# Query-row expansion in the edge loop run two batches ahead, in alternating halves of the quad PSUM banks

A Trainium2 kernel in raw Bass, reviewed for correctness before it was run.

## The reference

~~~python
import numpy as np
import jax
import jax.numpy as jnp
def _softmax(x, axis=-1):
    return jax.nn.softmax(x, axis=axis)
def _gelu(x):
    return jax.nn.gelu(x, approximate=True)
def _silu(x):
    return jax.nn.silu(x)
def _sigmoid(x):
    return jax.nn.sigmoid(x)
def _layernorm(x, axis=-1, eps=1e-05):
    m = jnp.mean(x, axis=axis, keepdims=True)
    v = jnp.var(x, axis=axis, keepdims=True)
    return (x - m) / jnp.sqrt(v + eps)
def _scatter_add(tgt, idx, src, axis=0):
    return tgt.at[idx].add(src)
def _segment_sum(src, seg, n):
    return jax.ops.segment_sum(src, seg, n)
kernel_name = 'mk_gnn_resnorm_d1_gnn_r8_697fc6'
def setup_inputs(seed: int=0):
    np.random.seed(seed)
    _w = jnp.asarray
    def _rec_inputs():
        import jax
        import jax.numpy as jnp
        _gk = jax.random.key(seed)
        x = -0.0003713 + 1 * jax.random.normal(jax.random.fold_in(_gk, 1), (6250, 256), jnp.float32)
        src = jax.random.randint(jax.random.fold_in(_gk, 2), (100000,), 0, 6250, jnp.int32)
        dst = jax.random.randint(jax.random.fold_in(_gk, 3), (100000,), 0, 6250, jnp.int32)
        _o = jnp.argsort(dst, stable=True)
        src = src[_o]
        dst = dst[_o]
        return (x, src, dst)
    x, src, dst = _rec_inputs()
    def _L0_gnn_setup():
        import jax, jax.numpy as jnp
        import numpy as np
        import math
        N_NODES = 6250
        N_EDGES = 200000
        C = 256
        H = 8
        HD = C // H
        def _layernorm(x, g, b, eps=1e-05):
            mu = jnp.mean(x, axis=-1, keepdims=True)
            var = jnp.mean(jnp.square(x - mu), axis=-1, keepdims=True)
            return (x - mu) * jax.lax.rsqrt(var + eps) * g + b
        key = jax.random.key(seed)
        ks = jax.random.split(key, 16)
        s = 0.02
        d = {'feat': jax.random.normal(ks[0], (N_NODES, C), jnp.float32), 'edge_src': jax.random.randint(ks[1], (N_EDGES,), 0, N_NODES), 'edge_dst': jax.random.randint(ks[2], (N_EDGES,), 0, N_NODES), 'Wq': jax.random.normal(ks[3], (C, C), jnp.float32) * s, 'bq': jnp.zeros((C,), jnp.float32), 'Wk': jax.random.normal(ks[4], (C, C), jnp.float32) * s, 'bk': jnp.zeros((C,), jnp.float32), 'Wv': jax.random.normal(ks[5], (C, C), jnp.float32) * s, 'bv': jnp.zeros((C,), jnp.float32), 'Wp': jax.random.normal(ks[6], (C, C), jnp.float32) * s, 'bp': jnp.zeros((C,), jnp.float32), 'ln_g': jnp.ones((C,), jnp.float32), 'ln_b': jnp.zeros((C,), jnp.float32), 'W1': jax.random.normal(ks[7], (4 * C, C), jnp.float32) * s, 'b1': jnp.zeros((4 * C,), jnp.float32), 'W2': jax.random.normal(ks[8], (C, 4 * C), jnp.float32) * s, 'b2': jnp.zeros((C,), jnp.float32)}
        return d
    _L0_gnn_all = _L0_gnn_setup()
    _L0_gnn_in = {k: v for k, v in _L0_gnn_all.items() if k in ('Wq', 'bq', 'Wk', 'bk', 'Wv', 'bv', 'Wp', 'bp', 'ln_g', 'ln_b', 'W1', 'b1', 'W2', 'b2')}
    del _L0_gnn_all
    return {'x': x, 'src': src, 'dst': dst, 'L0_gnn_Wq': _L0_gnn_in['Wq'], 'L0_gnn_bq': _L0_gnn_in['bq'], 'L0_gnn_Wk': _L0_gnn_in['Wk'], 'L0_gnn_bk': _L0_gnn_in['bk'], 'L0_gnn_Wv': _L0_gnn_in['Wv'], 'L0_gnn_bv': _L0_gnn_in['bv'], 'L0_gnn_Wp': _L0_gnn_in['Wp'], 'L0_gnn_bp': _L0_gnn_in['bp'], 'L0_gnn_ln_g': _L0_gnn_in['ln_g'], 'L0_gnn_ln_b': _L0_gnn_in['ln_b'], 'L0_gnn_W1': _L0_gnn_in['W1'], 'L0_gnn_b1': _L0_gnn_in['b1'], 'L0_gnn_W2': _L0_gnn_in['W2'], 'L0_gnn_b2': _L0_gnn_in['b2']}
def reference(x, src, dst, L0_gnn_Wq, L0_gnn_bq, L0_gnn_Wk, L0_gnn_bk, L0_gnn_Wv, L0_gnn_bv, L0_gnn_Wp, L0_gnn_bp, L0_gnn_ln_g, L0_gnn_ln_b, L0_gnn_W1, L0_gnn_b1, L0_gnn_W2, L0_gnn_b2):
    import jax
    import jax.numpy as jnp
    def _L0_gnn_ref(feat, edge_src, edge_dst, Wq, bq, Wk, bk, Wv, bv, Wp, bp, ln_g, ln_b, W1, b1, W2, b2):
        import jax, jax.numpy as jnp
        import numpy as np
        import math
        N_NODES = 6250
        N_EDGES = 200000
        C = 256
        H = 8
        HD = C // H
        def _layernorm(x, g, b, eps=1e-05):
            mu = jnp.mean(x, axis=-1, keepdims=True)
            var = jnp.mean(jnp.square(x - mu), axis=-1, keepdims=True)
            return (x - mu) * jax.lax.rsqrt(var + eps) * g + b
        n = feat.shape[0]
        q = (feat @ Wq.T + bq).reshape(n, H, HD)
        k = (feat @ Wk.T + bk).reshape(n, H, HD)
        v = (feat @ Wv.T + bv).reshape(n, H, HD)
        score = jnp.einsum('ehd,ehd->eh', q[edge_dst], k[edge_src])
        score = jnp.clip(score / math.sqrt(HD), -10.0, 10.0)
        smax = jax.ops.segment_max(score, edge_dst, num_segments=n)
        smax = jnp.where(jnp.isfinite(smax), smax, 0.0)
        ex = jnp.exp(score - smax[edge_dst])
        den = jax.ops.segment_sum(ex, edge_dst, num_segments=n)
        alpha = ex / den[edge_dst]
        wv = jax.ops.segment_sum(alpha[:, :, None] * v[edge_src], edge_dst, num_segments=n).reshape(n, C)
        y = wv @ Wp.T + bp
        x = feat + y
        h = _layernorm(x, ln_g, ln_b)
        h = jax.nn.gelu(h @ W1.T + b1, approximate=False) @ W2.T + b2
        return x + h
    x = _layernorm(x + _L0_gnn_ref(x, src, dst, L0_gnn_Wq, L0_gnn_bq, L0_gnn_Wk, L0_gnn_bk, L0_gnn_Wv, L0_gnn_bv, L0_gnn_Wp, L0_gnn_bp, L0_gnn_ln_g, L0_gnn_ln_b, L0_gnn_W1, L0_gnn_b1, L0_gnn_W2, L0_gnn_b2), axis=-1)
    return x
_drawn_inputs = setup_inputs
def setup_inputs(seed=0):
    import zlib
    import numpy as np
    out = dict(_drawn_inputs(seed))
    spreads = {'L0_gnn_bq': (0.0, 0.8),
     'L0_gnn_bk': (0.0, 0.8),
     'L0_gnn_bv': (0.0, 0.504),
     'L0_gnn_bp': (0.0, 0.1),
     'L0_gnn_ln_g': (1.0, 0.6),
     'L0_gnn_ln_b': (0.0, 0.8),
     'L0_gnn_b1': (0.0, 0.485),
     'L0_gnn_b2': (0.0, 0.1)}
    factors = {'L0_gnn_Wq': 8.0, 'L0_gnn_Wk': 8.0, 'L0_gnn_Wv': 4.196, 'L0_gnn_Wp': 2.694}
    for name, (base, spread) in spreads.items():
        noise = np.random.default_rng([zlib.crc32(name.encode()), seed]).standard_normal(out[name].shape)
        drawn = base * np.exp(spread * noise) if base else spread * noise
        out[name] = jnp.asarray(drawn.astype(out[name].dtype))
    for name, factor in factors.items():
        out[name] = (out[name] * factor).astype(out[name].dtype)
    return out
~~~

## The kernel before

This version passed the check below.

Parts that the change does not touch are left out, as marked.

~~~python
import concourse.bass as bass
from concourse import mybir
from contextlib import ExitStack
P = 128
C, H = 256, 8
HD = C // H
HIDDEN = 4 * C
KC = C // P
FC = HIDDEN // P
ACC = C + H
TILES = 4
SLOTS = 8
HALF_TURN = SLOTS // 2
HALF = 16
WIN = 32
WINDOW_STARTS = (0, 10, 25, 41)
PAIR_TILES = 2 * TILES
STORE_ROWS = 80
FIRST_OUT = WIN
CLIP = 10.0
SCALE = float(HD) ** -0.5
EPS = 1e-5
NORM_STEPS = 5 + 3 + 5 + 1
ROOT_MAGIC = float(0x5F3759DF)
NO_NODE = 1 << 20
SB = 2 * P
X_SLOTS = 5
ST_SLOTS = 4
EARLY_Q = 2
CHECK_FROM = 3
CHECK_STEPS = 13
BIAS_SPLIT = (14, 16, 18)
X_TILE = TILES - 1
X_COPIED = {5: 3, 7: 6}
EX_COL = 0
IOTA_COL = 2 * TILES * H
GENERAL_STEPS = 15 + FC + 2 * NORM_STEPS
def configure(nodes, edges):
# ... lines 39 to 41 left out
    NODES, EDGES = nodes, edges
    HALVES = -(-edges // (P * HALF))
    BATCHES = HALVES * HALF // TILES
    PAIRS = BATCHES // 2
    TURNS = -(-(BATCHES + 3) // SLOTS)
    LOOPED = max(TURNS - 7, 0) // 2
    LOOP_FROM = 6 if LOOPED else TURNS - 1
    X_TILES = [(turn, i) for turn in range(TURNS) for i in x_slots(turn)]
    EDGE_COLS = BATCHES * TILES
    FULL_TILES, REST = divmod(edges, P)
    UNITS = max(-(-(nodes + STORE_ROWS) // SB), EARLY_Q)
    Q_UNITS = EARLY_Q + TURNS - 1
    Q_CHECKED = (PAIRS - 2) // 4
    ROWS = UNITS * SB
    KV_HALVES = sum(kv_halves(u) for u in range(UNITS))
    SUPERBLOCKS = -(-nodes // SB)
    FIRST_ROWS = nodes - (SUPERBLOCKS - 1) * SB
    WINDOWS = -(-nodes // P)
    CHECKED = PAIRS // 4
    LAST_TILES = FULL_TILES - (PAIRS - 1) * PAIR_TILES
# ... lines 62 to 75 left out
def gnn_program(nc, xT, x, x_src, w_qkvT, b_kv, b_q, wpT, b_rows, ln_gb, w1T, b1, w2T, edge_src, edge_dst, edge_dstT,
                bases, out):
    f32, f32r, i32 = mybir.dt.float32, mybir.dt.float32r, mybir.dt.int32
    ALU, ACT, AX = mybir.AluOpType, mybir.ActivationFunctionType, mybir.AxisListType
    kv_dram = nc.dram_tensor("kv_rows", [KV_HALVES * P, 2 * C], f32).ap()
    q_dram = nc.dram_tensor("q_rows", [Q_UNITS * SB, C], f32).ap()
    agg_dram = nc.dram_tensor("agg_rows", [ROWS, ACC], f32).ap()
    ctx, early = ExitStack(), ExitStack()
    with ctx:
        def sb(name, shape, dt=f32, stack=ctx):
            return stack.enter_context(nc.sbuf_tensor(name, shape, dt))
        def sem(name):
            return ctx.enter_context(nc.semaphore(name))
# ... lines 89 to 165 left out
        quad = ctx.enter_context(nc.psum_tensor("quad", [P, 4, 512], f32))
        bank4 = ctx.enter_context(nc.psum_tensor("bank4", [P, 512], f32))
        bank5 = ctx.enter_context(nc.psum_tensor("bank5", [P, 512], f32))
        bank6 = ctx.enter_context(nc.psum_tensor("bank6", [P, 512], f32))
        bank7 = ctx.enter_context(nc.psum_tensor("bank7", [P, 512], f32))
# ... lines 171 to 397 left out
        def inverse_roots(tiles, step):
# ... lines 399 to 409 left out
            step(nc.vector.tensor_tensor(t, t, r, ALU.mult))
            step(nc.vector.scalar_tensor_tensor(y, t, 1.875, y, ALU.add, ALU.mult))
            step(nc.vector.scalar_tensor_tensor(shift, mv[:, tiles, 0:1], -1.0, y, ALU.mult, ALU.mult))
        def scale_rows(to, rows, first, tiles=range(2)):
            for a in tiles:
# ... lines 415 to 417 left out
        def norm_rows(to, rows, first):
            for a in range(2):
                last = nc.vector.tensor_scalar(to[:, a], rows[:, a], mv[:, first + a, 0:1],
                                               root[:, first + a, 0:1], ALU.subtract, ALU.mult)
            return last
        def node_rows(s, dram, rows):
# ... lines 424 to 437 left out
        def _(sp):
            def load_weight(t):
                ks, cols = weight_part(t)
                sp.dma_start(wqkv_in[:, ks, cols], w_qkvT.rearrange("(k p) n -> p k n", p=P)[:, ks, cols])\
                    .then_inc(s_w[t], 16)
            def load_unit(u):
# ... lines 444 to 447 left out
            def load_destination_rows(turn, t):
                cols = bass.ds(turn * (SLOTS * P) + t * (HALF_TURN * P), HALF_TURN * P)
                sp.dma_start(dst_rows[:, t], edge_dstT[:, cols]).then_inc(s_drow[t], 16)
            load_weight(0)
            load_unit(0)
# ... lines 453 to 487 left out
            def load_q_windows(p, slot):
# ... lines 489 to 491 left out
                for i in range(TILES):
                    sp.dma_start(qwin[WIN * i:WIN * (i + 1), slot], q_dram[bass.ds(base + WINDOW_STARTS[i], WIN), :])\
                        .then_inc(s_qwin[slot], 16)
            def load_next_rows(turn, t):
# ... lines 496 to 525 left out
            def load_weights(turn, i):
# ... lines 527 to 532 left out
                if (turn, i) in ((1, 3), (1, 5)):
                    fs = slice((i // 4) * FC // 2 * P, (i // 4 + 1) * FC // 2 * P)
                    sp.dma_start(w2_sb[:, (i // 4) * FC // 2 * C:(i // 4 + 1) * FC // 2 * C]
                                 .rearrange("p (k n) -> p k n", k=FC // 2),
# ... lines 537 to 561 left out
            def edges(turn, r, parity):
                for i in range(SLOTS):
                    n = SLOTS * turn + i
                    done = 4 * turn + i // 2 - 2
                    if i == 0 and exists(turn - 1, Q_UNITS - EARLY_Q):
# ... lines 567 to 605 left out
            def general():
                sp.sem_inc(g_turn, 1)
                def window(w):
                    sp.wait_ge(g_turn, w * (HALVES * HALF) + 1)
                    sp.sem_inc(s_gate_sp, 1)
                    sp.dma_start(qwin[:, 0], q_dram[bass.ds(w * P, P), :]).then_inc(g_q, 16)
                def group(n, g):
                    sp.wait_ge(g_turn, n * HALF + 1)
# ... lines 614 to 636 left out
        def _(pool):
# ... lines 638 to 672 left out
            def edges(turn, r, parity):
                for i in range(SLOTS):
                    n = SLOTS * turn + i
                    buffer = 2 * parity + i // 4
                    if not exists(n, BATCHES):
                        continue
                    if i % 4 == 0:
                        pool.wait_ge(s_src[buffer], 16 * (r + 1))
                    if exists(n - SLOTS, BATCHES):
                        pool.wait_ge(s_ev, n - SLOTS + 1)
                    pool.sem_inc(s_gate_pool, 1)
                    for t in range(X_TILE if i in x_slots(turn) else gathered(n)):
# ... lines 685 to 695 left out
            on_general(pool, general)
        @block.tensor
        def _(pe):
            def split_matmul(rows, terms):
                passes = [(l[i], r[j]) for i, j in ((0, 0), (0, 1), (1, 0)) for l, r in terms]
                for n, (lhsT, rhs) in enumerate(passes):
                    last = nc.tensor.matmul(rows, lhsT, rhs, start=(n == 0), stop=(n == len(passes) - 1))
                return last
            def first_rows(rows):
# ... lines 705 to 707 left out
                for k in range(KC):
                    pe.wait_ge(s_whi, k + 1)
                    nc.tensor.matmul(rows, x_hi[k], w_hi[k], start=(k == 0), stop=False)
                for k in range(KC):
                    pe.wait_ge(s_wlo, k + 1)
                    nc.tensor.matmul(rows, x_hi[k], w_lo[k], start=False, stop=False)
                pe.wait_ge(s_xlo, 1)
                for k in range(KC):
                    last = nc.tensor.matmul(rows, x_lo[k], w_hi[k], start=False, stop=(k == KC - 1))
                return last
            for u in range(UNITS):
                if u:
                    pe.wait_ge(s_xlo, u + 1)
                for a in range(kv_halves(u)):
                    n = 2 * u + a
                    if n >= 4:
                        pe.wait_ge(s_kvb, n - 3)
                    if n == 0:
                        first_rows(quad[:, 0, :]).then_inc(s_mm, 1)
                        continue
                    split_matmul(quad[:, n % 4, :], [(
                        [xT_parts[:, u % 2, part, k, a * P:(a + 1) * P] for part in range(2)],
                        [wqkv_sb[:, part, k, C:3 * C] for part in range(2)],
                    ) for k in range(KC)]).then_inc(s_mm, 1)
                if u >= EARLY_Q:
                    continue
                if u >= 2:
                    pe.wait_ge(s_qb, u - 1)
                if u == 0:
                    pe.wait_ge(s_whi, KC + 1)
                    pe.wait_ge(s_wlo, KC + 1)
                for a in range(2):
                    rows = (bank4, bank5)[u % 2][:, a * C:(a + 1) * C]
                    last = split_matmul(rows, [(
                        [xT_parts[:, u % 2, part, k, a * P:(a + 1) * P] for part in range(2)],
                        [wqkv_sb[:, part, k, 0:C] for part in range(2)],
                    ) for k in range(KC)])
                last.then_inc(s_qm, 1)
            def merge(p, slot):
                pe.wait_ge(s_stc, p + 1)
                pe.wait_ge(s_csel, p + 1)
                nc.tensor.matmul(bank4[:, 0:ACC], place[:, slot % 2], staged[:, slot % 2], start=True, stop=True)\
                    .then_inc(s_mrg, 1)
            def q_rows(n, slot, p, uses):
                pe.wait_ge(s_qwin[slot // 2], 64 * uses)
                pe.wait_ge(s_ohT, p + 1)
                if exists(n - 1, BATCHES):
                    pe.wait_ge(s_prod, n)
                cols = slice(slot % 2 * P, (slot % 2 + 1) * P)
                for i in range(TILES):
                    rows = slice(WIN * i, WIN * (i + 1))
                    last = nc.tensor.matmul(quad[:, i, 0:C], onehotT[rows, slot // 2, cols], qwin[rows, slot // 2],
                                            start=True, stop=True)
                last.then_inc(s_qe, 1)
            def sums(n, slot, p):
                pe.wait_ge(s_ev, n + 1)
                if slot % 2 == 0 and exists(p - 1, PAIRS):
                    pe.wait_ge(s_accc, p)
                for i in range(TILES):
                    last = nc.tensor.matmul(bank4[WIN * i:WIN * (i + 1), 0:ACC],
                                            onehot[:, slot // 2, TILES * (slot % 2) + i, :], ev[:, slot % 4, i],
                                            start=(slot % 2 == 0 and (i > 0 or not exists(p - 1, PAIRS))),
                                            stop=(slot % 2 == 1), skip_group_check=(i == 0))
                last.then_inc(s_part, 1)
            def project_q(turn):
                pe.wait_ge(f_xq, 16 * (turn + 1))
                if exists(turn - 3, SUPERBLOCKS):
                    pe.wait_ge(f_z, turn - 2)
                for a in range(2):
                    bias_matmul(bank6[:, a * C:(a + 1) * C], 6 * C)
                    for k in range(KC):
                        last = nc.tensor.matmul(bank6[:, a * C:(a + 1) * C], xq_sb[:, k, a * P:(a + 1) * P],
                                                wqkv_in[:, k, 0:C], start=False, stop=(k == KC - 1))
                last.then_inc(f_qm, 1)
            def transpose_x(turn, i):
                if exists(turn - 2, SUPERBLOCKS):
                    pe.wait_ge(f_ev, 4 * (turn - 1))
                k = x_index(turn, i)
                pe.wait_ge(s_xrow, k + 1)
                for j in range(KC):
                    last = nc.tensor.transpose(bank7[:, j * P:(j + 1) * P], distance[:, j * P:(j + 1) * P], ident[:])
                last.then_inc(s_xgT, 1)
            def project_x(turn, i):
                pe.wait_ge(s_xgTc, x_index(turn, i) + 1)
                bias_matmul(bank7[:], 4 * C)
                for j in range(KC):
                    last = nc.tensor.matmul(bank7[:], xgT[:, j], wqkv_in[:, j, C:3 * C], start=False, stop=(j == KC - 1))
                last.then_inc(s_xkvm, 1)
            def transpose_wv(s):
                pe.wait_ge(f_wv, s + 1)
                if exists(s + 1, Q_UNITS - EARLY_Q):
                    pe.wait_ge(f_qb, s + 2)
                if exists(s - 2, SUPERBLOCKS):
                    pe.wait_ge(f_z, s - 1)
                wv_transposes().then_inc(f_wvT, 1)
            def project_out(s):
                pe.wait_ge(f_wvTc, s + 1)
                if isinstance(s, int) and s == 0:
                    pe.wait_ge(s_wp, 16)
                out_projection().then_inc(f_y, 1)
            def transpose_h(s):
                pe.wait_ge(f_hn, s + 1)
                if exists(s - 1, SUPERBLOCKS):
                    pe.wait_ge(f_ev, 4 * s)
                h_transposes().then_inc(f_hTp, 1)
            def ffn1(s, pair):
                pe.wait_ge(f_hT, s + 1)
                if pair == 0 and isinstance(s, int) and s == 0:
                    pe.wait_ge(s_w1, 32)
                if pair > 0:
                    pe.wait_ge(f_ev, 4 * s + pair)
                ffn1_pair(pair).then_inc(f_f1, 1)
            def ffn2(s, part):
                if part == 0 and isinstance(s, int) and s == 0:
                    pe.wait_ge(s_w2, 32)
                if part == 0:
                    pe.wait_ge(f_gelu, s + 1)
                    if exists(s + 1, SUPERBLOCKS):
                        pe.wait_ge(f_x2, s + 2)
                    else:
                        pe.wait_ge(f_z, s)
                last = ffn2_part(F2_PARTS[part])
                if part == 2:
                    last.then_inc(f_f2, 1)
            def edges(turn, r, parity):
                for i in range(SLOTS):
                    n = SLOTS * turn + i
                    if exists(n + 1, BATCHES):
                        q_rows(n + 1, (i + 1) % SLOTS, 4 * turn + (i + 1) // 2, turn + (i + 1) // SLOTS + 1)
                    if i % 2 == 0 and exists(4 * turn + i // 2 - 2, PAIRS):
                        merge(4 * turn + i // 2 - 2, (i // 2 + 2) % 4)
                    if i != 5:
                        node_steps(turn, i)
                    if exists(n - 2, BATCHES):
                        sums(n - 2, (i - 2) % SLOTS, 4 * turn + (i - 2) // 2)
                    if i == 5:
                        node_steps(turn, i)
            def last_ffn1(s, pair, bank):
                pe.wait_ge(f_hT, s + 1)
                ffn1_pair(pair, quad[:, bank]).then_inc(f_f1, 1)
            def node_steps(turn, i):
                ends = isinstance(turn, int) and turn == TURNS - 1
                if i <= 3 and exists(turn - 2, SUPERBLOCKS):
                    ffn1(turn - 2, i)
                if i + 3 in x_slots(turn):
                    transpose_x(turn, i + 3)
                if i + 2 in x_slots(turn):
                    project_x(turn, i + 2)
                if i == 1 and exists(turn, Q_UNITS - EARLY_Q):
                    project_q(turn)
                if i == 3 and exists(turn - 1, SUPERBLOCKS):
                    transpose_wv(turn - 1)
                if i == 4 and exists(turn - 1, SUPERBLOCKS):
                    project_out(turn - 1)
                if i == 7 and not ends and exists(turn - 1, SUPERBLOCKS):
                    transpose_h(turn - 1)
                if i >= 5 and not ends and exists(turn - 2, SUPERBLOCKS):
                    ffn2(turn - 2, i - 5)
            pe.wait_ge(s_const, 9)
            pe.wait_ge(s_place, 2)
            pe.wait_ge(s_kvb, KV_HALVES)
            pe.wait_ge(s_qb, EARLY_Q)
            pe.wait_ge(s_chk, 8)
            nc.tensor.transpose(bank6[0:1, 0:P], margins[:, 4:5], ident[:]).then_inc(s_chkT, 1)
            pe.wait_ge(s_iota, 1)
            q_rows(0, 0, 0, 1)
            pe.wait_ge(s_bias, 2)
            pe.wait_ge(s_lo, 16)
            pe.wait_ge(s_chk, 11)
            turns(pe, edges)
            s = SUPERBLOCKS - 1
            pe.wait_ge(f_gelu, s - 1)
            pe.wait_ge(s_prod, BATCHES)
            ffn2_part(range(FC), quad[:, 1]).then_inc(f_f2, 1)
            pe.wait_ge(f_wv, s + 1)
            pe.wait_ge(s_accc, PAIRS)
            wv_transposes(bank4).then_inc(f_wvT, 1)
            transpose_h(s - 1)
            pe.wait_ge(f_x2, s)
            project_out(s)
            last_ffn1(s - 1, 0, 2)
            last_ffn1(s - 1, 1, 3)
            last_ffn1(s - 1, 2, 0)
            pe.wait_ge(f_z, s - 1)
            last_ffn1(s - 1, 3, 1)
            pe.wait_ge(f_tail, FC // 2)
            ffn2_part(range(FC // 2), bank4)
            pe.wait_ge(f_tail, FC)
            ffn2_part(range(FC // 2, FC), bank4).then_inc(f_f2, 1)
            pe.wait_ge(f_hn, s + 1)
            h_transposes().then_inc(f_hTp, 1)
            for pair in range(4):
                last_ffn1(s, pair, (2, 3, 0, 1)[pair])
            pe.wait_ge(s_ev, BATCHES)
            pe.wait_ge(f_x2, s + 1)
            for a, bank in enumerate((bank5, bank6)):
                rows = bank[:, 0:C]
                bias_matmul(rows, 2 * C)
                for f in range(FC):
                    if a == 0:
                        pe.wait_ge(f_tail, FC + f + 1)
                    done = nc.tensor.matmul(rows, hid[:, f, a * P:(a + 1) * P], w2_sb[:, f * C:(f + 1) * C],
                                            start=False, stop=(f == FC - 1))
                done.then_inc(f_f2, 1)
            def general():
                def tile(m, n, i):
                    pe.wait_ge(g_oh, m + 1)
                    nc.tensor.transpose(bank4[:, 0:P], g_onehot[:], ident[:]).then_inc(g_ohT, 1)
                    pe.wait_ge(g_ohTc, m + 1)
                    nc.tensor.matmul(quad[:, 0, 0:C], onehotT[:, 0, 0:P], qwin[:, 0], start=True, stop=True)\
                        .then_inc(g_qe, 1)
                    pe.wait_ge(g_ev, m + 1)
                    nc.tensor.matmul(bank5[:, 0:ACC], g_onehot[:], ev[:, 0, 0], start=True, stop=True)\
                        .then_inc(g_acc, 1)
                def window(w):
# ... lines 923 to 942 left out
        def _(act):
# ... lines 944 to 949 left out
            def weight_high(t):
                ks, cols = weight_part(t)
                act.wait_ge(s_w[t], 16)
                nc.scalar.activation(wqkv_sb[:, 0, ks, cols], wqkv_in[:, ks, cols], ACT.Copy).then_inc(s_whi, 1)
            weight_high(0)
            x_high(0)
# ... lines 956 to 962 left out
            def transposed_onehots(p, slot, uses):
# ... lines 964 to 969 left out
                if exists(p - 4, PAIRS):
                    act.wait_ge(s_qe, 2 * p - 6)
                nc.scalar.activation(onehotT[:, slot], distance[:], ACT.Relu, scale=-1.0, bias=one_col[:])                    .then_inc(s_ohT, 1)
            def exponent(n, slot):
                act.wait_ge(s_clip, n + 1)
                if exists(n - 1, BATCHES):
                    act.wait_ge(s_ev, n)
                if exists(n - 4, BATCHES):
                    act.wait_ge(s_part, n - 3)
                first = EX_COL + slot % 2 * TILES * H
# ... lines 980 to 1011 left out
            def copy_x_kv(turn, i):
                act.wait_ge(s_xkvm, x_index(turn, i) + 1)
                if exists(turn - 1, TURNS):
                    act.wait_ge(s_ev, SLOTS * (turn - 1) + i + 1)
                nc.scalar.activation(kv[:, i, X_TILE, :], bank7[:], ACT.Copy).then_inc(s_xkv, 1)
            def norm_h(c):
# ... lines 1018 to 1046 left out
            def last_gelus(s):
                act.wait_ge(f_f2, s)
                for f in range(FC):
                    act.wait_ge(f_f1, 4 * s + f // 2 + 1)
                    nc.scalar.activation(hid[:, f], quad[:, (2, 3, 0, 1)[f // 2], f % 2 * SB:(f % 2 + 1) * SB],
                                         ACT.Gelu, bias=b1_sb[:, f:f + 1]).then_inc(f_tail, 1)
            def node_steps(turn, i):
# ... lines 1054 to 1073 left out
            def edges(turn, r, parity):
                for i in range(SLOTS):
                    n = SLOTS * turn + i
                    if exists(n - 1, BATCHES):
                        exponent(n - 1, (i - 1) % SLOTS)
                    done = 4 * turn + i // 2 - 2
                    if i % 2 == 0 and exists(done, PAIRS):
                        copy_sums(done, (i // 2 + 2) % 4)
                    if i % 2 == 0 and exists(done + 1, PAIRS):
                        select_carry(done + 1, (i // 2 + 3) % 4)
                    if isinstance(turn, int) and n == BATCHES:
                        gelu(SUPERBLOCKS - 3, range(FC // 2))
                    node_steps(turn, i)
                    if i % 2 == 1 and exists(done + 1, PAIRS):
                        stage(done + 1, (i // 2 + 3) % 4)
                    if isinstance(turn, int) and n == BATCHES + 1:
                        gelu(SUPERBLOCKS - 3, range(FC // 2, FC))
                    if i % 2 == 0 and exists(4 * turn + i // 2 + 2, PAIRS):
# ... lines 1092 to 1120 left out
            def general():
                def tile(m, n, i):
                    act.wait_ge(g_ohT, m + 1)
                    nc.scalar.activation(onehotT[:, 0, 0:P], bank4[:, 0:P], ACT.Copy).then_inc(g_ohTc, 1)
                    act.wait_ge(g_clip, m + 1)
                    nc.scalar.activation(ev[:, 0, 0, C:ACC], clipped[:, 0, 0:H], ACT.Exp, scale=SCALE)\
# ... lines 1127 to 1143 left out
        def _(dve):
# ... lines 1145 to 1148 left out
            def add_biases(u):
                for a in range(kv_halves(u)):
                    n = 2 * u + a
                    dve.wait_ge(s_mm, n + 1)
                    if a == 0 and u >= ST_SLOTS:
                        dve.wait_ge(s_kvst[u % ST_SLOTS], 16 * (u // ST_SLOTS))
                    nc.vector.tensor_tensor(kv_out[:, u % ST_SLOTS, a], quad[:, n % 4, :], bkv_sb[:], ALU.add)\
                        .then_inc(s_kvb, 1)
                if u >= EARLY_Q:
# ... lines 1158 to 1174 left out
            def copy_last_pair(kind, values):
                for odd in range(2):
                    full = (LAST_TILES + 1 - odd) // 2
                    cols = slice(TILES * odd, TILES * odd + full)
                    if full:
                        done = nc.vector.tensor_copy(parts[:, kind, cols],
                                                     values[:, last_pair + cols.start:last_pair + cols.stop])
                if REST and LAST_TILES < PAIR_TILES:
                    c = TILES * (LAST_TILES % 2) + LAST_TILES // 2
# ... lines 1184 to 1186 left out
            def check_step(k):
# ... lines 1188 to 1201 left out
                if k == 2:
                    nc.vector.tensor_scalar(minus_start[:], bases_sb[:, 0:PAIRS], place_row[:], -1.0,
                                            ALU.add, ALU.mult).then_inc(s_start, 1)
                    nc.vector.tensor_tensor(base_rise[:], bases_sb[:, 1:PAIRS + 1], bases_sb[:, 0:PAIRS],
                                            ALU.subtract).then_inc(s_rise, 1)
# ... lines 1207 to 1233 left out
                if k == 12:
                    dve.wait_ge(s_chk, 5)
                    nc.vector.tensor_scalar(margins[:, 3:4], margins[:, 1:2], -1.0, float(WIN - 1), ALU.mult, ALU.add)\
                        .then_inc(s_chk, 1)
                    nc.vector.tensor_tensor(margins[:, 5:6], margins[:, 0:1], margins[:, 2:3], ALU.min)\
# ... lines 1239 to 1242 left out
            def set_flag():
                dve.wait_ge(s_chkT, 1)
                dve.wait_ge(s_rise, 1)
                nc.vector.tensor_scalar(slack[:, 0:PAIRS], base_rise[0:1], -1.0, float(STORE_ROWS - 1), ALU.mult, ALU.add)
                nc.vector.tensor_tensor(slack[:, PAIRS:PAIRS + CHECKED],
                                        bases_sb[0:1, 0:4 * CHECKED].rearrange("p (s f) -> p s f", f=4)[:, :, 3],
# ... lines 1249 to 1258 left out
            def weight_low(t):
                ks, cols = weight_part(t)
                dve.wait_ge(s_whi, t + 1)
                nc.vector.tensor_tensor(wqkv_sb[:, 1, ks, cols], wqkv_in[:, ks, cols],
                                        wqkv_sb[:, 0, ks, cols].bitcast(f32), ALU.subtract).then_inc(s_wlo, 1)
            weight_low(0)
            x_low(0)
            for t in range(1, KC + 1):
                weight_low(t)
            x_low(1)
            dve.wait_ge(s_bq, 32)
            for u in range(UNITS):
                add_biases(u)
                if u + 2 < UNITS:
                    x_low(u + 2)
                if u == min(BIAS_SPLIT[1], UNITS - 1):
                    dve.wait_ge(s_bias, 1)
                    nc.vector.tensor_tensor(bias_lo[:], bias_in[:], bias_rows[0:1].bitcast(f32), ALU.subtract)\
                        .then_inc(s_bias, 1)
                for k in range(CHECK_STEPS):
                    if u == min(CHECK_FROM + k, UNITS - 1):
                        check_step(k)
            def onehots(p, slot):
                if exists(p - 1, PAIRS):
                    dve.wait_ge(s_exp, 2 * p - 1)
                if exists(p - 4, PAIRS):
                    dve.wait_ge(s_part, 2 * p - 6)
                nc.vector.tensor_tensor(onehot[:, slot],
                                        dloc[:, bass.ds(p * PAIR_TILES, PAIR_TILES)].unsqueeze(2)
                                        .broadcast_to([P, PAIR_TILES, WIN]),
                                        bank5[:, IOTA_COL:IOTA_COL + WIN].unsqueeze(1)
                                        .broadcast_to([P, PAIR_TILES, WIN]),
                                        ALU.is_equal).then_inc(s_oh, 1)
            def products(n, slot, turn):
                dve.wait_ge(s_kv[slot], kv_done(turn, slot) - 16 * (TILES - gathered(n)))
                if slot in x_slots(turn):
                    dve.wait_ge(s_xkv, x_index(turn, slot) + 1)
                dve.wait_ge(s_qe, n + 1)
                if exists(n - 2, BATCHES):
                    dve.wait_ge(s_score, n - 1)
                nc.vector.tensor_tensor(prod[:, slot % 2].rearrange("p (i c) -> p i c", c=C), kv[:, slot, :, 0:C],
                                        quad[:, :, 0:C], ALU.mult).then_inc(s_prod, 1)
            def scores(n, slot):
                dve.wait_ge(s_prod, n + 1)
                if exists(n - 2, BATCHES):
                    dve.wait_ge(s_clip, n - 1)
                nc.vector.tensor_reduce(score[:, slot % 2], prod[:, slot % 2].rearrange("p (h d) -> p h d", d=HD),
                                        AX.X, ALU.add).then_inc(s_score, 1)
            def clip(n, slot):
                dve.wait_ge(s_score, n + 1)
                if exists(n - 2, BATCHES):
                    dve.wait_ge(s_exp, n - 1)
                nc.vector.tensor_scalar(clipped[:, slot % 2], score[:, slot % 2], CLIP / SCALE, -CLIP / SCALE,
                                        ALU.min, ALU.max).then_inc(s_clip, 1)
            def weight(n, slot):
                dve.wait_ge(s_exp, n + 1)
                first = EX_COL + slot % 2 * TILES * H
                nc.vector.tensor_tensor(ev[:, slot % 4, :, 0:C].rearrange("p i (h d) -> p i h d", d=HD),
                                        kv[:, slot, :, C:2 * C].rearrange("p i (h d) -> p i h d", d=HD),
                                        bank5[:, first:first + TILES * H].rearrange("p (i h) -> p i h", h=H)
                                        .unsqueeze(3).broadcast_to([P, TILES, H, HD]),
                                        ALU.mult).then_inc(s_ev, 1)
            def normalise(s):
                dve.wait_ge(f_agg, 16 * (s + 1))
                if exists(s - 1, SUPERBLOCKS):
                    dve.wait_ge(f_rden, s)
                guard_den().then_inc(f_den, 1)
                dve.wait_ge(f_den, s + 1)
                if exists(s - 1, SUPERBLOCKS):
                    dve.wait_ge(f_wv, s)
                invert_den().then_inc(f_rden, 1)
                dve.wait_ge(f_rden, s + 1)
                if exists(s - 1, SUPERBLOCKS):
                    dve.wait_ge(f_wvT, s)
                divide_sums().then_inc(f_wv, 1)
            def residual(s, x_rows=x_in):
                dve.wait_ge(f_y, s + 1)
                dve.wait_ge(f_x, 16 * (s + 1))
# ... lines 1337 to 1351 left out
            def norm_tiles(c):
                return slice(0 if exists(c, SUPERBLOCKS) else 2, 4 if exists(c - 2, SUPERBLOCKS) else 2)
            def norm_step(c, steps):
                def step(*instructions):
# ... lines 1356 to 1381 left out
            def edges(turn, r, parity):
                for i in range(SLOTS):
                    n = SLOTS * turn + i
                    if exists(n - 1, BATCHES):
                        clip(n - 1, (i - 1) % SLOTS)
                    if exists(n, BATCHES):
                        products(n, i, turn)
                    if i % 2 == 0 and exists(4 * turn + i // 2, PAIRS):
                        onehots(4 * turn + i // 2, i // 2)
                    if exists(n - 2, BATCHES):
                        weight(n - 2, (i - 2) % SLOTS)
                    node_steps(turn, i)
                    if exists(n, BATCHES):
                        scores(n, i)
                    if i == 0 and exists(turn - 3, SUPERBLOCKS):
# ... lines 1397 to 1401 left out
            normalise(s)
            output(s - 2, quad[:, 1])
            residual_twice(s - 1)
            residual(s, q_next)
# ... lines 1406 to 1413 left out
            for a, bank in enumerate((bank5, bank6)):
                tiles = slice(2 + a, 3 + a)
                dve.wait_ge(f_f2, s + 1 + a)
                nc.vector.tensor_tensor(z[:, a], bank[:, 0:C], xx[:, a], ALU.add).then_inc(f_z, 1)
# ... lines 1418 to 1420 left out
            def general():
# ... lines 1422 to 1438 left out
                def tile(m, n, i):
# ... lines 1440 to 1442 left out
                    dve.wait_ge(g_qe, m + 1)
                    nc.vector.tensor_tensor(prod[:, 0, 0:C], kv[:, 0, 0, 0:C], quad[:, 0, 0:C], ALU.mult)\
                        .then_inc(g_prod, 1)
                    dve.wait_ge(g_prod, m + 1)
# ... lines 1447 to 1452 left out
                    nc.vector.tensor_tensor(ev[:, 0, 0, 0:C].rearrange("p (h d) -> p h d", d=HD),
                                            kv[:, 0, 0, C:2 * C].rearrange("p (h d) -> p h d", d=HD),
                                            ev[:, 0, 0, C:ACC].unsqueeze(2).broadcast_to([P, H, HD]),
                                            ALU.mult).then_inc(g_ev, 1)
                    dve.wait_ge(g_acc, m + 1)
                    nc.vector.tensor_tensor(acc_sb[:, 0], acc_sb[:, 0], bank5[:, 0:ACC], ALU.add)\
# ... lines 1459 to 1465 left out
                def nodes(s):
# ... lines 1467 to 1478 left out
                    step(second_residual())
                    moments(slice(0, 2), step)
                    inverse_roots(slice(0, 2), step)
                    step(norm_rows(hn, x2, 0))
                    steps[0] = steps[0] + 4 + FC
                    dve.wait_ge(g_node, steps[0])
                    step(output_sum())
                    moments(slice(2, 4), step)
                    inverse_roots(slice(2, 4), step)
                    step(norm_rows(y_out, z, 2))
                    dve.sem_inc(s_gate_dve, 1)
                general_nodes(dve, nodes)
            on_general(dve, general)
def kernel(**inputs):
# ... lines 1493 to 1502 left out
    tiles_dst = dst.reshape(EDGE_COLS, P)[order]
    rows_dst = np.full((TURNS * SLOTS, TILES, P), NO_NODE, dst.dtype)
    rows_dst[:BATCHES] = tiles_dst.reshape(BATCHES, TILES, P)
    firsts = np.minimum(np.arange(PAIRS) * PAIR_TILES * P, EDGES - 1)
    bases = np.concatenate([np.zeros(1, dst.dtype), dst[firsts[1:]], np.full(1, NODES - 1, dst.dtype)])
    arrays = {
        "xT": np.concatenate([x.T, np.zeros((C, (Q_UNITS + 1) * SB - NODES), x.dtype)], axis=1),
        "x": x,
        "x_src": src.reshape(EDGE_COLS, P)[order][[(SLOTS * turn + i) * TILES + X_TILE for turn, i in X_TILES]].T,
        "w_qkvT": np.concatenate([a[p + "Wq"], a[p + "Wk"], a[p + "Wv"]], axis=0).T,
        "b_kv": np.concatenate([a[p + "bk"], a[p + "bv"]])[None],
# ... lines 1514 to 1528 left out
    for name, v in arrays.items():
        args.append(nc.dram_tensor(name, v.shape, mybir.dt.from_np(v.dtype), kind="ExternalInput").ap())
    args.append(nc.dram_tensor("out", (NODES, C), mybir.dt.float32, kind="ExternalOutput").ap())
# ... lines 1532 to 1535 left out
~~~

## The change

The change takes the query-row matmuls off the critical path between TensorE and VectorE. Each batch needs only 256 of the 512 columns in each `quad` bank, so even batches use the lower half and odd batches the upper half. TensorE can then expand the rows of batch n+2 while VectorE still has batch n+1 to multiply. The wait on `s_prod` is relaxed by one batch, and the first two batches are expanded before the loop.

~~~diff
--- before.py
+++ after.py
@@ -750,14 +750,15 @@
                     .then_inc(s_mrg, 1)
             def q_rows(n, slot, p, uses):
                 pe.wait_ge(s_qwin[slot // 2], 64 * uses)
                 pe.wait_ge(s_ohT, p + 1)
-                if exists(n - 1, BATCHES):
-                    pe.wait_ge(s_prod, n)
+                if exists(n - 2, BATCHES):
+                    pe.wait_ge(s_prod, n - 1)
                 cols = slice(slot % 2 * P, (slot % 2 + 1) * P)
+                half = slice(slot % 2 * C, (slot % 2 + 1) * C)
                 for i in range(TILES):
                     rows = slice(WIN * i, WIN * (i + 1))
-                    last = nc.tensor.matmul(quad[:, i, 0:C], onehotT[rows, slot // 2, cols], qwin[rows, slot // 2],
+                    last = nc.tensor.matmul(quad[:, i, half], onehotT[rows, slot // 2, cols], qwin[rows, slot // 2],
                                             start=True, stop=True)
                 last.then_inc(s_qe, 1)
             def sums(n, slot, p):
                 pe.wait_ge(s_ev, n + 1)
@@ -831,10 +832,10 @@
                     last.then_inc(f_f2, 1)
             def edges(turn, r, parity):
                 for i in range(SLOTS):
                     n = SLOTS * turn + i
-                    if exists(n + 1, BATCHES):
-                        q_rows(n + 1, (i + 1) % SLOTS, 4 * turn + (i + 1) // 2, turn + (i + 1) // SLOTS + 1)
+                    if exists(n + 2, BATCHES):
+                        q_rows(n + 2, (i + 2) % SLOTS, 4 * turn + (i + 2) // 2, turn + (i + 2) // SLOTS + 1)
                     if i % 2 == 0 and exists(4 * turn + i // 2 - 2, PAIRS):
                         merge(4 * turn + i // 2 - 2, (i // 2 + 2) % 4)
                     if i != 5:
                         node_steps(turn, i)
@@ -869,9 +870,10 @@
             pe.wait_ge(s_qb, EARLY_Q)
             pe.wait_ge(s_chk, 8)
             nc.tensor.transpose(bank6[0:1, 0:P], margins[:, 4:5], ident[:]).then_inc(s_chkT, 1)
             pe.wait_ge(s_iota, 1)
-            q_rows(0, 0, 0, 1)
+            for n in range(2):
+                q_rows(n, n, 0, 1)
             pe.wait_ge(s_bias, 2)
             pe.wait_ge(s_lo, 16)
             pe.wait_ge(s_chk, 11)
             turns(pe, edges)
@@ -1296,9 +1298,9 @@
                 dve.wait_ge(s_qe, n + 1)
                 if exists(n - 2, BATCHES):
                     dve.wait_ge(s_score, n - 1)
                 nc.vector.tensor_tensor(prod[:, slot % 2].rearrange("p (i c) -> p i c", c=C), kv[:, slot, :, 0:C],
-                                        quad[:, :, 0:C], ALU.mult).then_inc(s_prod, 1)
+                                        quad[:, :, slot % 2 * C:(slot % 2 + 1) * C], ALU.mult).then_inc(s_prod, 1)
             def scores(n, slot):
                 dve.wait_ge(s_prod, n + 1)
                 if exists(n - 2, BATCHES):
                     dve.wait_ge(s_clip, n - 1)
~~~

## The check

The check is the build for the chip, then a run in the instruction-level simulator with its race detector on. The run must end, and the outputs must be finite and agree with the reference within bounds. The ways it can end:

A. it passes
B. a data race: two accesses to the same memory (SBUF, PSUM or DRAM) that nothing orders, a PSUM bank conflict among them
C. a semaphore race: a wait that different increments can meet, or an increment or clear that is not ordered with a wait and can change what the wait sees
D. deadlock or hang: instructions wait on each other for ever, whether the build finds the cycle, the simulator stops, or the run times out
E. NaN or inf turns up in an output or on the way
F. wrong values: finite, but they differ from the reference by more than the check allows
G. a read of memory that was never written or still holds another tile's data, or an access out of bounds
H. the build refuses the kernel: no space, an operand or instruction that the hardware rules do not allow, or a check of the builder such as low-precision accumulation
I. the chip stops the program with an error

## The review, before the run

**Least trusted: `quad`, written by TensorE in `q_rows` and read by VectorE in `products`.**

Before the change, `q_rows(n)` waited `s_prod >= n`, so `products(n-1)` had finished before TensorE wrote. In the other direction, `products(n)` waits `s_qe >= n+1`. The two engines therefore never held the four banks together.

Now `q_rows(n)` waits `s_prod >= n-1`, which covers `products(n-2)`, the previous user of the same half. As bytes this is complete: batch n and batch n-1 use disjoint columns.

As banks it is not complete. `quad[:, i, half]` stays in bank i for both halves. The output has 128 partitions, since `cols` is 128 wide, so all four quadrants are shared. The Trainium skill's PSUM page says that a TensorE write and a VectorE read of one bank and quadrant collide even at disjoint columns. It says to guard by bank rather than by address.

Worked case, turn 0:
- Before the loop, `q_rows(0)` and `q_rows(1)` bring `s_qe` to 2.
- At PE step 0, `q_rows(2)` waits `s_prod >= 1`, then writes columns 0:256 of banks 0 to 3.
- After `products(0)`, VectorE runs `onehots(0)`, `scores(0)`, `clip(0)` and then `products(1)`.
- `products(1)` waits `s_qe >= 2`, which is already met, and reads columns 256:512 of the same four banks.
- No shown wait makes `products(1)` follow `q_rows(2)`, and `q_rows(2)` does not wait for `products(1)`.

Search for an indirect order in steady state, `q_rows(n+2)` against `products(n+1)`:
- The `s_exp >= n-1` wait in `clip(n)` and `weight(n-2)` reaches `exponent(n-2)`. Through the even-step `copy_sums`, that reaches back at most to about PE step n-2.
- `s_xkv` for slot n+1 rests on `project_x` at PE step n-1, before `q_rows(n+2)`; for slot 7, though, `copy_x_kv` also follows `copy_sums`, which waits for the merge that TensorE issues after `q_rows(n+2)`.
- `sums(n-3)` orders TensorE after `weight(n-3)`, which is in DVE step n-1, before `products(n+1)`.
- Except where slot 7 waits for `s_xkv`, none of these closes the pair. VectorE usually has other work in between, but a TensorE delayed by FFN steps can land on the read.

The rest of the kernel keeps bank discipline. `exponent` alternates its columns in `bank5` by `slot % 2`, yet waits `s_ev >= n` rather than n-1. `onehots` waits `s_exp >= 2*p - 1`, although `IOTA_COL` is disjoint from the exponent columns. Those waits serve only to separate engines on a bank, and `quad` has just lost its equivalent.

**Checked and found safe**
- Indices: for n+2, slot `(i + 2) % SLOTS`, pair `4 * turn + (i + 2) // 2` and uses `turn + (i + 2) // SLOTS + 1` are right. For i = 6 they give slot 0, the next turn's first pair and the next use.
- Parity: writer and reader both select by `slot % 2`, and SLOTS is even, so parity survives the turn boundary.
- `onehotT` reuse: ACT waits `s_qe >= 2 * p - 6`, which still covers both batches of pair p-4. ACT step 2k prepares pair k+2, while PE step 2k needs pair k+1.
- Deadlock: PE step n still waits `s_prod >= n+1`, as before. From TensorE, `products(n)` needs `q_rows(n)` and `project_x` from step n-2, and in slot 7 also the merge of step n-1, all before PE step n. The window loads are partly unseen, but `Q_CHECKED = (PAIRS - 2) // 4` fits loading pair k+2 at step 2k.
- Tail: there are 196 batches. `exists(n + 2, BATCHES)` issues the last expansion at n = 193, so `s_qe` ends at 196. The epilogue waits `s_prod >= BATCHES` before reusing `quad`.
- Written bits: each `q_rows` matmul is a one-instruction group. `start=True` clears bits in the other half but leaves its data, and nothing accumulates there.
- First use: `pe.wait_ge(s_kvb, KV_HALVES)` frees all four banks from the projection phase.
- Shapes: `[P, 4, 256]` matches the old operand, and 256 columns stay inside one bank. Numerics are unchanged.
- The general path uses `quad[:, 0, 0:C]` on its own and is untouched.

Chances: A 8%, B 84%, C 1%, D 2%, E 0.5%, F 1.5%, G 1.5%, H 0.5%, I 1%.

Forecast: B.

## The result

The version failed with a data race.

~~~text
PsumBankConflict: PSUM bank conflict (core 0): DVE READ(quad) and the earlier PE WRITE(quad) both use PSUM bank 0, partitions 0-31, and nothing orders them: the earlier instruction is PE instruction #324 and engine DVE is only synchronized with PE instructions through #323. Two engines may not access one 2048-byte PSUM bank within the same 32-partition quadrant at the same time, reads included and whether or not their bytes overlap (here partitions 0-127 on PE and 0-127 on DVE): the bank is one single-ported RAM per partition and the hardware does not arbitrate. On trn2 the NEFF runs to completion and NRT reports TRAINIUM_NC_ERROR_TYPE_PSUM_COLLISION (NRT_EXEC_COMPLETED_WITH_ERR, code 1004), a colliding read can return corrupted data and a colliding Activation or DVE write is mostly dropped; measured for every pairing of a PE write, an Activation read or write and a DVE read or write in one block, clean across quadrants and across banks. Order the two with a semaphore wait, or put them on different banks. (neuron-cc's scheduler fences such pairs, in a pass concourse does not run; Tile serializes the accesses to each PSUM bank.)
Prior Instruction I-4527 :  PE Matmult wait:S[transposed_onehots_ready]>=1 out=[dt.float32@quad_set+256:[[2048, 128], [1, 256]]] in=[dt.float32@qwin_set:[[1024, 32], [1, 256]], dt.float32@onehotT_set+128:[[1024, 32], [1, 128]]] start_tensor_calc=True stop_tensor_calc=True tile_size=(32, 128) tile_position=(0, 0) 
Current Instruction I-8505 : DVE TensorTensor wait:S[q_rows_ready]>=1 out=[dt.float32@prod_set:[[2048, 128], [1, 1024]]] in=[dt.float32@kv_set:[[16384, 128], [512, 4], [1, 256]], dt.float32@quad_set:[[2048, 128], [512, 4], [1, 256]]] op=AluOpType.mult  update:S[prod_ready]++1
~~~

## Why

**The pair in the message.** Both instructions can be identified from their operands.

- The earlier one writes `quad_set+256`, reads `onehotT_set+128` and waits `transposed_onehots_ready` >= 1. In `q_rows`, offset 256 is `half` for an odd slot, 128 is `cols` for an odd slot, and `pe.wait_ge(s_ohT, p + 1)` with value 1 gives p = 0. With `tile_position=(0, 0)` and 32 rows, this is the i = 0 matmul of `q_rows(1, 1, 0, 1)`, the second call of the new `for n in range(2):`.
- The later one is the multiply of `products(0)`. It waits `q_rows_ready` >= 1, which is `dve.wait_ge(s_qe, n + 1)` with n = 0, and it reads `quad` from offset 0.

**Why nothing orders them.** `q_rows(0)` ends with `last.then_inc(s_qe, 1)`, so `s_qe` becomes 1. VectorE is then synchronized with TensorE through #323. The next matmul, #324, already belongs to batch 1.

For n = 1 the new guard `if exists(n - 2, BATCHES):` is false, so `q_rows(1)` waits on no `s_prod` value at all. `products(0)` does not wait for `s_qe` to reach 2. Either may run first, or both at once.

The bytes are disjoint: columns 256:512 against 0:256. The bank is not. `quad` has shape `[P, 4, 512]` in fp32, so `quad[:, i, half]` lies in bank i for both halves, over partitions 0-127. The checker needs no more than that.

**Before the change.** `q_rows(1)` waited `s_prod` >= 1, so it followed `products(0)`. In general `s_prod >= n` placed `q_rows(n)` after `products(n-1)`. Together with `s_qe >= n+1` in `products`, this alternated the two engines on all four banks. The new wait, `s_prod >= n - 1`, protects only the previous user of the same half.

**Repair.** None is shown. One that the printed code supports is to restore the wait `pe.wait_ge(s_prod, n)` under `exists(n - 1, BATCHES)`, the one-batch lead in `edges`, and the single `q_rows(0, 0, 0, 1)` before the loop. The alternating halves may then stay but gain nothing; that mix is not run. Undoing everything gives the version that passed.

Lesser repairs are doubtful, and all are not run:

- A wait added only to the second call before the loop would remove the reported pair and leave `q_rows(n+2)` against `products(n+1)` inside it.
- Restoring the strict wait but keeping the two-batch lead makes TensorE step n wait for `products(n+1)`. That product follows VectorE's `node_steps` of step n, whose waits are left out above, so a deadlock cannot be ruled out.
- Giving each parity two whole banks would put two of the four `WIN`-row tiles into one bank. These are different row tiles of the array, and the Trainium skill's PSUM page says such writes to one bank and quadrant collide too.

**No part in the fault.** The slot, pair and use arithmetic of `q_rows(n + 2, ...)` plays none, and neither does the column choice in `products`, which matches the writer.

**Not settled.** The run shows one conflict. Later trips look unordered from the printed waits, but no run shows it, and some waits are left out.

## On a chip

Yes, wherever the two accesses really overlap in time: the skill's PSUM page says a TensorE write and a VectorE read of one bank and quadrant raise the collision error (status 1004) even at disjoint columns, and that colliding reads mostly return wrong data. Here that could corrupt `prod` and then the scores. Nothing shown says how often the timing of this kernel brings the two together.

## The review in hindsight

The forecast was right. The deciding step was reading the relaxed `s_prod >= n-1` wait twice, once as bytes (complete) and once as banks (incomplete), after noticing that `quad[:, i, half]` keeps both halves in bank i.

There is a real flaw. The worked case says that the calls before the loop "bring `s_qe` to 2" and then goes straight to `q_rows(2)` against `products(1)`. It skips the first and plainest instance. Of `s_qe`, `products(0)` needs only the value 1, while `q_rows(1)` passes no `s_prod` wait because `exists(-1, BATCHES)` is false. That is the pair the tool reported. It needs no long search for indirect chains, since `q_rows(1)` directly follows `q_rows(0)` ahead of the loop.

The "First use" line cleared the four banks only of the projection phase and did not set the two opening expansions against the first product.

## What to carry to other kernels

When a PSUM buffer is split into alternating parts so that TensorE can run ahead of a reader, ask whether the parts lie in different banks or quadrants; disjoint columns of one bank and quadrant still need the full wait. When a wait is relaxed by one trip, list what else it ordered besides reuse of the same bytes. Try the first trips as well, where `exists(...)` guards drop waits altogether. Before spreading row-tiled matmuls over fewer banks, check that no two row tiles then write one bank and quadrant.
